# A change to a kernel

A Trainium2 kernel in raw Bass. Each change is traced through the code before it is run; then its result is given, and at the end why.

## The inputs

From the reference program:

~~~python
kernel_name = 'mk_vit_tower_postln_d2_tok_img256_r4_d77a67'
~~~

The reference program's inputs, by name, type and shape:

~~~text
x: float32 [8, 1, 1024, 64]
L0_tok_d_gamma_batched: float32 [1024, 1024]
L0_tok_Wq: float32 [64, 64]
L0_tok_bq: float32 [64]
L0_tok_Wk: float32 [64, 64]
L0_tok_bk: float32 [64]
L0_tok_Wv: float32 [64, 64]
L0_tok_bv: float32 [64]
L0_tok_Wo: float32 [64, 64]
L0_tok_bo: float32 [64]
L0_tok_prelu_a: float32 []
L0_attn_in_proj_w: float32 [256, 64]
L0_attn_conv_w: float32 [128, 1, 4]
L0_attn_conv_b: float32 [128]
L0_attn_sel_w: float32 [48, 128]
L0_attn_dt_w: float32 [128, 16]
L0_attn_dt_b: float32 [128]
L0_attn_A: float32 [128, 16]
L0_attn_D_param: float32 [128]
L0_attn_out_w: float32 [64, 128]
L0_ffn_gate_w: float32 [64, 16]
L0_ffn_gate_b: float32 [16]
L0_ffn_w1: float32 [16, 64, 128]
L0_ffn_w2: float32 [16, 64, 128]
L0_ffn_w3: float32 [16, 128, 64]
L1_attn_w_qkv: float32 [192, 64]
L1_attn_w_proj: float32 [64, 64]
L1_attn_b_proj: float32 [64]
L1_attn_rel_bias: float32 [127]
L1_ffn_route_id: int32 [64]
L1_ffn_Wi: float32 [128, 64]
L1_ffn_bi: float32 [128]
L1_ffn_Wr: float32 [2, 16, 128, 128]
L1_ffn_br: float32 [2, 16, 128]
L1_ffn_Ws: float32 [2, 1, 128, 128]
L1_ffn_bs: float32 [2, 1, 128]
L1_ffn_Wo: float32 [64, 128]
L1_ffn_bo: float32 [64]
~~~

## The kernel

This version passes the check below. Parts that the changes do not touch are left out, as marked.

~~~python
from contextlib import ExitStack
import numpy as np
import concourse.bass as bass
from concourse import mybir
F32 = mybir.dt.float32
BF16 = mybir.dt.bfloat16
I32 = mybir.dt.int32
ALU = mybir.AluOpType
ACT = mybir.ActivationFunctionType
AX = mybir.AxisListType
P = 128
B, T, D = 8, 1024, 64
PAIRS = B // 2
NT = T // P
CH = 512
NC = T // CH
HT = NT // NC
NCH = 256
NN = T // NCH
E = 128
NS = 16
NX = 16
HID = 128
WS, H, HD = 64, 8, 8
NW = T // WS
# ... lines 26 to 31 stand in the diff
OUT_STEPS = [range(OUT_DONE[j], OUT_DONE[j + 1]) for j in range(STEPS)]
MIDDLE_LATE = 3
LOW_LATE = (5, 7)
# ... lines 35 to 38 left out
K_SPLIT = 3
EPS = 1e-5
SUM_STEPS = 6
# ... lines 42 to 50 stand in the diff
    logit_ps=1, x_high=NN, x_rest=NN, x_low=1, x_split=1, x_copied=1, x_third=4, top_diff=1, top_silu=1,
    gates_ready=1, gatesT_ps=1, gates_hi=1, gates_split=1,
    hh_ps=4 * NX, silu_ready=4 * NX, hidden=4 * NX, expert_ps=4 * NX, gate_ps=4 * NX, gate_sb=4 * NX, gated=4 * NX,
# ... lines 54 to 58 left out
    l1_first=NC, l1_second=NC,
    r_ready=2 * NC, squared=4 * NN, var_ps=4 * NN, rstd=4 * NN, h_ready=4 * NN,
)
def build_tower(nc, i, out):
    with ExitStack() as ctx:
        def sb(name, shape, dt=F32):
            return ctx.enter_context(nc.sbuf_tensor(name, shape, dt))
        sem = {n: ctx.enter_context(nc.semaphore(n)) for n in PER}
# ... lines 67 to 71 left out
        decay_loaded = [ctx.enter_context(nc.semaphore(f"decay_loaded{s}")) for s in range(NT)]
# ... lines 73 to 75 left out
        padded = ctx.enter_context(nc.semaphore("padded"))
        conv_folded = ctx.enter_context(nc.semaphore("conv_folded"))
# ... lines 78 to 81 left out
        act_chain = ctx.enter_context(nc.semaphore("act_chain"))
        pair_done = ctx.enter_context(nc.semaphore("pair_done"))
        decayT = sb("decayT", [P, NT, T])
        wq_bd = sb("wq_bd", [P, P])
        wk_bd = sb("wk_bd", [P, P])
        wvo_bd = sb("wvo_bd", [P, P])
        wvT = sb("wvT", [D, D])
# ... lines 89 to 96 stand in the diff
        w_dt = sb("w_dt", [P, E])
        gate_bd = sb("gate_bd", [P, 2 * NX])
        w_a = sb("w_a", [P, 2, NX, HID], BF16)
# ... lines 100 to 113 left out
        route = sb("route", [1, B * NT], I32)
# ... lines 115 to 120 left out
        def v(name, k=0):
            return vec[:, VEC[name] + k:VEC[name] + k + 1]
        vo_row = sb("vo_row", [P, P])
        gate_row = rows[:, 0:NX]
# ... lines 125 to 138 stand in the diff
        dt = steps[:, 0:2 * T].rearrange("p (g t) -> p g t", g=2)
# ... lines 140 to 146 stand in the diff
        table = work[:, 0:LAYERS * NX * WCOL].rearrange("p (l e c) -> p l e c", l=LAYERS, e=NX)
        wsT = scratch[:, 6, 0:LAYERS * HID].rearrange("p (l c) -> p l c", l=LAYERS)
        in_src = scratch[:, 10, 0:E]
        out_sum = scratch[:, 7, 0:(NX + 4) * D // 2].rearrange("p (a b) -> p a b", a=NX + 4)
        w12 = [scratch[:, 4:6], scratch[:, 8:10]]
        x_a = xc[:, 0, :].bitcast(BF16).rearrange("p (g t) -> p g t", g=2)
        x_b = xc[:, 1, :].bitcast(BF16).rearrange("p (g t) -> p g t", g=2)
        x_part = zs[:, 0, :].bitcast(BF16).rearrange("p (k t) -> p k t", k=2)
        x_left = zs[:, 1, :]
        logits, logits2, hit, pick1, pick2, gates = [
            scratch[:, 8 + k // 4, (k % 4) * 256:(k % 4 + 1) * 256].rearrange("p (g e) -> p g e", e=NX)
            for k in range(6)]
        m1 = sb("m1", [P, NT * 2])
        m2 = sb("m2", [P, NT * 2])
        mo = sb("mo", [P, NT * 2])
        g1 = sb("g1", [P, NT * 2])
        g2 = sb("g2", [P, NT * 2])
        gates4 = scratch[:, 10, :].rearrange("p (t r x) -> p t r x", t=NT, r=4)
        gatesT = scratch[:, 11, 0:CH].bitcast(BF16)
        gates_left = scratch[:, 1, :]
        vb = sb("vb", [P, NW, H // 2, 2, 2, HD + 1])
        qb = scratch[:, 8:10].rearrange("p a (w q) -> p (a w) q", q=P)
        rmax = sb("rmax", [P, 2, H])
        rsum = sb("rsum", [P, 2, H])
        ps = ctx.enter_context(nc.psum_tensor("ps", [P, 8, CH], F32))
        def banks(k, n=2):
            return ps[:, k:k + n, :].rearrange("p a b -> p (a b)")
# ... lines 174 to 213 left out
        def norm_chunk(bank, c):
            return banks(bank)[:, c * NCH:(c + 1) * NCH]
# ... lines 216 to 220 left out
        def at(pair, name, n):
            return pair * PER[name] + n
# ... lines 223 to 227 left out
        def _(sp):
# ... lines 229 to 234 left out
                sp.dma_start(dst, src).then_inc(mix_loaded, 16)
            sp.dma_start(xT[:, :], i["x_first"]).then_inc(sem["x_loaded"], 16)
            sp.wait_ge(zeroed, 2)
# ... lines 238 to 244 stand in the diff
                (aq_bd[0:D, 0:D], i["aqT"]), (aq_bd[D:P, D:P], i["aqT"]),
                (ak_bd[0:D, 0:D], i["akT"]), (ak_bd[D:P, D:P], i["akT"]),
                (av_bd[0:D, 0:D], i["avT"]), (av_bd[D:P, D:P], i["avT"]),
# ... lines 248 to 252 left out
            def move(pair, more):
                sp.wait_ge(sem["h_ready"], at(pair, "h_ready", NN))
                sp.wait_ge(sem["stored"], 16)
                if more:
                    sp.dma_start(xT[:, :], i["x_next"][:, bass.ts(pair, T)]).then_inc(sem["x_loaded"], 16)
                for g in range(2):
                    for j in range(NT):
                        expert = sp.value_load(route[:, bass.ds(pair * (2 * NT) + (g * NT + j), 1)],
# ... lines 261 to 265 left out
                sp.dma_start(out[:, bass.ts(pair, T)], h[4][:, :]).then_inc(sem["stored"], 16)
# ... lines 267 to 271 left out
        def _(pool):
            pool.memset(wq_bd[:, :], 0.0)
            pool.memset(wk_bd[:, :], 0.0)
            pool.memset(wvo_bd[:, :], 0.0).then_inc(zeroed, 1)
            pool.memset(gate_bd[:, :], 0.0)
            pool.memset(aq_bd[:, :], 0.0)
# ... lines 278 to 287 stand in the diff
                pool.tensor_tensor(wsT[:, l, :], wsT[:, l, :], ident, ALU.add).then_inc(shared_ready, 1)
            pool.wait_ge(mix_loaded, 16 * MIX_LOADS)
            pool.wait_ge(shared_ready, LAYERS)
            for l in range(LAYERS):
                t = table[:, l, :, 0:HID]
                pool.tensor_tensor(t, t, wsT[:, l, :].unsqueeze(1).to_broadcast([P, NX, HID]), ALU.add)
# ... lines 294 to 302 stand in the diff
            for k in range(1, SUM_STEPS):
                half //= 2
                pool.wait_ge(out_centred, k)
                pool.tensor_tensor(out_sum[:, :, 0:half], out_sum[:, :, 0:half], out_sum[:, :, half:2 * half],
                                   ALU.add).then_inc(out_centred, 1)
            pool.wait_ge(out_centred, SUM_STEPS)
            pool.tensor_scalar(out_sum[:, :, 0], out_sum[:, :, 0], 1.0 / D, 1.0, ALU.mult, ALU.mult)\
                .then_inc(out_centred, 1)
            pool.wait_ge(out_centred, SUM_STEPS + 1)
            pool.tensor_tensor(to_model[:, :, :], to_model[:, :, :],
                               out_sum[:, :, 0:1].to_broadcast([P, NX + 4, D]),
# ... lines 314 to 316 left out
            for m in range(2):
                w = w12[m].rearrange("p a b -> p (a b)").rearrange("p (e c) -> p e c", e=NX)
                left = scratch[:, 10:12].rearrange("p a b -> p (a b)").rearrange("p (e c) -> p e c", e=NX)
                pool.tensor_scalar(w_a[:, m], w, 1.0, 1.0, ALU.mult, ALU.mult).then_inc(w12_split, 1)
# ... lines 321 to 323 left out
                pool.tensor_scalar(w_b[:, m], left, 1.0, 1.0, ALU.mult, ALU.mult).then_inc(w12_split, 1)
                pool.wait_ge(w12_split, 5 * m + 3)
                pool.tensor_tensor(w_c[0][0:D, m], left[0:D], w_b[0:D, m], ALU.subtract)
                pool.tensor_scalar(w_c[1][0:D, m], w_a[0:D, m], 1.0, 1.0, ALU.mult, ALU.mult).then_inc(w12_split, 1)
                pool.wait_ge(w12_split, 5 * m + 4)
                pool.tensor_tensor(w_c[1][D:P, m], left[D:P], w_b[D:P, m], ALU.subtract)
                pool.tensor_scalar(w_c[0][D:P, m], w_a[D:P, m], 1.0, 1.0, ALU.mult, ALU.mult).then_inc(w12_split, 1)
                pool.wait_ge(w12_split, 5 * m + 5)
            with pool.Fori(0, PAIRS) as pair:
                for g in range(2):
                    for n in range(NS):
                        k = g * NS + n
                        if k in U_LATE:
# ... lines 337 to 339 left out
                            pool.tensor_tensor(u[:, 1, cols], dt[:, 1, cols], xc[:, 1, cols],
                                               ALU.mult).then_inc(sem["u_late"], 1)
# ... lines 342 to 345 left out
                        if k < 2 * NS - 1:
                            pool.tensor_tensor(hc_slot(k), hs_slot(k), c_slot(k), ALU.mult).then_inc(sem["hc_ready"], 1)
                for c in range(NC):
                    cols = slice(c * CH, (c + 1) * CH)
                    pool.tensor_tensor(hc_slot(k)[:, cols], hs_slot(k)[:, cols], c_slot(k)[:, cols],
                                       ALU.mult).then_inc(sem["hc_ready"], 1)
                pool.wait_ge(sem["x_low"], at(pair, "x_low", 1))
                for c in range(NC):
                    cols = slice(c * CH, (c + 1) * CH)
                    for g in range(2):
                        own, other = slice(D * g, D * g + D), slice(D * (1 - g), D * (1 - g) + D)
# ... lines 357 to 361 left out
                for j in range(2 * NX - 2):
# ... lines 363 to 366 left out
                    pool.tensor_tensor(acc[:, cols], gated_out(j), acc[:, cols] if j >= 2 else h[1][:, cols],
                                       ALU.add).then_inc(sem["summed"], 2)
# ... lines 369 to 378 left out
        def _(pe):
# ... lines 380 to 382 left out
            pe.matmul(ps[:, 5, 0:D], v("bv")[0:D].to_broadcast([D, P]), wo_tok[:, :], start=True, stop=True)
            pe.matmul(ps[:, 6, 0:2], centre, vec[:, VEC["b_proj"]:VEC["b_proj"] + 2], start=True, stop=True)
            pe.matmul(ps[:, 7, 0:E], sel_dt[:, :], dt_wT[:, :], start=True, stop=True).then_inc(fold_ps, 1)
            with pe.Fori(0, PAIRS) as pair:
                mm = pe.matmul
                def norm(k):
                    for c in range(NN):
                        pe.wait_ge(sem["squared"], at(pair, "squared", NN * k + c + 1))
                        mm(ps[:, VAR_BANKS[k][c], 0:NCH], average, sq[:, c * NCH:(c + 1) * NCH], start=True, stop=True)\
                            .then_inc(sem["var_ps"], 1)
                pe.wait_ge(sem["x_loaded"], at(pair, "x_loaded", 16))
                for c in range(NC):
                    mm(ps[:, c, :], wq_bd[:, :], xT[:, c * CH:(c + 1) * CH], start=True, stop=True)\
                        .then_inc(sem["q_ps"], 1)
                pe.wait_ge(pair_done, pair + 1)
                for c in range(NC):
                    mm(ps[:, 2 + c, :], wk_bd[:, :], xT[:, c * CH:(c + 1) * CH], start=True, stop=True)\
                        .then_inc(sem["k_ps"], 1)
                pe.wait_ge(fold_sb, 1)
                for t in range(NT):
                    m = mm(ps[:, 6 + t // 4, (t % 4) * P:(t % 4 + 1) * P], xT[:, t * P:(t + 1) * P], wvo_bd[:, :],
# ... lines 404 to 451 stand in the diff
                    for c in range(NC):
                        m = mm(ps[:, DT_BANK[g] + c, :], w_dt[:, :], xc[:, g, c * CH:(c + 1) * CH],
                               start=True, stop=True)
                    m.then_inc(sem["dt_ps"], 1)
                def spread_b(k):
                    g, n = divmod(k, NS)
                    pe.wait_ge(sem["sel_split"], at(pair, "sel_split", 1 + NC * g))
# ... lines 459 to 461 left out
                    for c in range(NC):
                        m = mm(ps[:, 2 * (k % 2) + c, :], pick[:, n:n + 1].to_broadcast([P, P]),
                               bc[:, g, c * CH:(c + 1) * CH], start=True, stop=True)
                    m.then_inc(sem["b_ps"], 1)
                def spread_c(k):
                    g, n = divmod(k, NS)
# ... lines 468 to 471 left out
                    for c in range(NC):
                        m = mm(ps[:, 4 + c, :], pick[:, NS + n:NS + n + 1].to_broadcast([P, P]),
                               bc[:, g, c * CH:(c + 1) * CH], start=True, stop=True)
                    m.then_inc(sem["c_ps"], 1)
                def sum_states(k):
                    g, n = divmod(k, NS)
                    pe.wait_ge(sem["hc_ready"], at(pair, "hc_ready", k + 1))
                    if n == 0:
                        pe.wait_ge(sem["sel_read"], at(pair, "sel_read", 2))
# ... lines 481 to 655 left out
                for c in range(NC):
                    pe.wait_ge(sem["l1_first"], at(pair, "l1_first", c + 1))
# ... lines 658 to 664 left out
        def _(act):
# ... lines 666 to 678 left out
            act.activation(w_dt[:, :], ps[:, 7, 0:E], ACT.Copy).then_inc(fold_sb, 1)
            with act.Fori(0, PAIRS) as pair:
# ... lines 681 to 683 left out
                def norm(k):
                    for c in range(NN):
# ... lines 686 to 691 left out
                        act.activation(sq[:, c * NCH:(c + 1) * NCH], res_chunk(k, c), ACT.Square,
                                       bias=res_bias(k) if k >= 2 else 0.0).then_inc(sem["squared"], 1)
                    before = count[0]
                    for c in range(NN + 1):
                        if c < NN:
                            act.wait_ge(sem["var_ps"], at(pair, "var_ps", NN * k + c + 1))
                            act.activation(rs[:, c * NCH:(c + 1) * NCH], ps[:, VAR_BANKS[k][c], 0:NCH], ACT.Ln,
                                           bias=v("eps")).then_inc(act_chain, 1)
                        if c:
                            cols = slice((c - 1) * NCH, c * NCH)
                            act.wait_ge(act_chain, pair * per + before + c)
                            act.activation(rs[:, cols], rs[:, cols], ACT.Exp, scale=-0.5).then_inc(sem["rstd"], 1)
                    count[0] += NN
# ... lines 705 to 726 stand in the diff
                    act.wait_ge(sem["sel_ps"], at(pair, "sel_ps", g + 1))
                    act.activation(bc[:, g, :], banks(SEL_BANK[g]), ACT.Copy).then_inc(sem["sel_hi"], 1)
                def dt_above(g):
                    act.wait_ge(sem["dt_ps"], at(pair, "dt_ps", g + 1))
                    act.activation(dt_pos(g), banks(DT_BANK[g]), ACT.Relu, bias=v("dt_b"))
                def dt_size(g):
                    act.activation(dt_neg(g), banks(DT_BANK[g]), ACT.Abs, bias=v("dt_b")).then_inc(sem["dt_read"], 1)
# ... lines 734 to 736 left out
                def log_dt(g):
                    act.wait_ge(sem["dt_exp"], at(pair, "dt_exp", g + 1))
                    act.activation(dt_neg(g), dt_neg(g), ACT.Ln, bias=v("one")).then_inc(sem["dt_ln"], 1)
# ... lines 740 to 746 left out
                def copy_c(k):
# ... lines 748 to 750 left out
                    act.activation(c_slot(k), banks(4), ACT.Copy).then_inc(sem["c_sb"], 1)
# ... lines 752 to 763 left out
                for k in range(2, 2 * NS):
# ... lines 765 to 769 left out
                    if k == NS + 2:
                        act.wait_ge(sem["y_summed"], at(pair, "y_summed", NS))
                        act.activation(y_sum, banks(6), ACT.Copy).then_inc(sem["y_copied"], 1)
# ... lines 773 to 776 left out
                for g in range(2):
                    own = slice(D * g, D * g + D)
# ... lines 779 to 781 left out
                for g in range(2):
                    own, other = slice(D * g, D * g + D), slice(D * (1 - g), D * (1 - g) + D)
                    m = act.activation(x_a[other, g, cols], x_left[own, cols], ACT.Copy)
                m.then_inc(sem["x_copied"], 1)
                for j in range(STEPS):
                    if j == LEAD - 1:
                        act.wait_ge(sem["gatesT_ps"], at(pair, "gatesT_ps", 1))
                        act.activation(gatesT, banks(6), ACT.Copy).then_inc(sem["gates_hi"], 1)
                    for k in (2 * j, 2 * j + 1) if j < 2 * NX else ():
# ... lines 791 to 795 left out
                        if k == 0:
                            act.wait_ge(sem["top_diff"], at(pair, "top_diff", 1))
                            act.activation(g2[:, :], g1[:, :], ACT.Silu).then_inc(sem["top_silu"], 1)
# ... lines 799 to 805 left out
                def q_blocks(c):
                    act.wait_ge(sem["aq_ps"], at(pair, "aq_ps", c + 1))
                    for g in range(2):
                        half = slice(D * g, D * g + D)
# ... lines 810 to 843 left out
                for c in range(NC):
                    act.wait_ge(sem["f_in_ps"], at(pair, "f_in_ps", 2 * c + 1))
                    act.activation(ffn_in(0, 0)[:, c * CH:(c + 1) * CH], ps[:, c, :], ACT.Relu, bias=v("bi"))\
                       .then_inc(sem["f0_first"], 1)
                for l in range(LAYERS):
                    name = "l0_ps" if l == 0 else "l1_ps"
                    for c in range(NC):
                        act.wait_ge(sem[name], at(pair, name, 2 * c + 1))
                        for t in range(c * HT, (c + 1) * HT):
                            m = act.activation(ffn_in(l + 1, 0)[:, t * P:(t + 1) * P],
                                               ps[:, (4 if l == 0 else 0) + c, (t % HT) * P:(t % HT + 1) * P],
                                               ACT.Relu, bias=w_ring[:, l, 0, t, HID:HID + 1])
                        m.then_inc(sem["l0_first" if l == 0 else "l1_first"], 1)
                norm(3)
# ... lines 858 to 870 stand in the diff
                count, per = [0], DVE_CHAIN
                def then(ins):
                    link(dve, dve_chain, per, pair, count, ins)
                def norm(k):
                    for c in range(NN):
                        cols = slice(c * NCH, (c + 1) * NCH)
                        r = res_chunk(k, c)
                        dve.wait_ge(sem["rstd"], at(pair, "rstd", NN * k + c + 1))
                        if k >= 2:
                            dve.scalar_tensor_tensor(out=h[k + 1][:, cols], in0=r, scalar=res_bias(k), in1=rs[:, cols],
                                                     op0=ALU.add, op1=ALU.mult).then_inc(sem["h_ready"], 1)
                        else:
                            dve.tensor_tensor(h[k + 1][:, cols], r, rs[:, cols], ALU.mult)\
# ... lines 884 to 893 left out
                def rest(c):
                    cols = slice(c * NCH, (c + 1) * NCH)
                    dve.wait_ge(sem["x_high"], at(pair, "x_high", c + 1))
                    dve.tensor_tensor(x_left[:, cols], h[1][:, cols], x_part[:, 0, cols],
# ... lines 898 to 946 stand in the diff
                    dve.wait_ge(sem["sel_hi"], at(pair, "sel_hi", g + 1))
                    dve.tensor_tensor(rest_of(g)[D:P], banks(SEL_BANK[g])[D:P], bc[D:P, g, :], ALU.subtract)\
                       .then_inc(sem["sel_read"], 1)
                def split_middle(g):
                    dve.wait_ge(sem["sel_read"], at(pair, "sel_read", g + 1))
                    then(dve.tensor_copy(bc[D:P, g, :], rest_of(g)[D:P]))
                def split_low(g, cols):
                    dve.tensor_tensor(bc[96:P, g, cols], rest_of(g)[96:P, cols], bc[96:P, g, cols], ALU.subtract)\
                       .then_inc(sem["sel_split"], 1)
# ... lines 956 to 959 left out
                split_low(0, slice(0, T))
                dve.wait_ge(sem["dt_ln"], at(pair, "dt_ln", 1))
                dve.tensor_tensor(dt[:, 0, :], dt_pos(0), dt_neg(0), ALU.add).then_inc(sem["dt_ready"], 1)
                dve.wait_ge(sem["dt_ready"], at(pair, "dt_ready", 1))
                dve.tensor_tensor(u[:, 0, :], dt[:, 0, :], xc[:, 0, :], ALU.mult).then_inc(sem["u_ready"], 1)
# ... lines 965 to 973 left out
                def scan(k):
# ... lines 975 to 978 left out
                    dve.tensor_tensor_scan(hs_slot(k), dA_slot(k), dbu_slot(k), 0.0,
                                           ALU.mult, ALU.add).then_inc(sem["scanned"], 1)
# ... lines 981 to 984 left out
                for k in range(1, 2 * NS):
# ... lines 986 to 993 left out
                    if k in DT_LATE:
# ... lines 995 to 997 left out
                        dve.tensor_tensor(dt[:, 1, cols], dt_pos(1)[:, cols], dt_neg(1)[:, cols],
                                          ALU.add).then_inc(sem["dt_late"], 1)
# ... lines 1000 to 1003 left out
                        dve.scalar_tensor_tensor(out=u[:, 0, cols], in0=xc[:, 0, cols], scalar=v("D"),
                                                 in1=y_sum[:, cols], op0=ALU.mult, op1=ALU.add)\
# ... lines 1006 to 1012 left out
                for c in range(NC):
                    cols = slice(c * CH, (c + 1) * CH)
                    dve.wait_ge(sem["y_summed"], at(pair, "y_summed", 2 * NS + c))
                    dve.scalar_tensor_tensor(out=u[:, 1, cols], in0=xc[:, 1, cols], scalar=v("D"),
                                             in1=ps[:, 6 + c, :], op0=ALU.mult, op1=ALU.add).then_inc(sem["y_read"], 1)
# ... lines 1018 to 1023 left out
                for g in range(2):
                    own, other = slice(D * g, D * g + D), slice(D * (1 - g), D * (1 - g) + D)
# ... lines 1026 to 1029 left out
                def multiply(k):
# ... lines 1031 to 1033 left out
                    dve.tensor_tensor(hidden_slot(k), scratch[:, 0, (k % 2) * CH:(k % 2 + 1) * CH], ps[:, 2 + k % 2, :],
                                      ALU.mult).then_inc(sem["hidden"], 1)
# ... lines 1036 to 1069 left out
                dve.tensor_copy(gates4, gates[:, :, :].rearrange("p (t g) e -> p t (g e)", g=2).unsqueeze(2)
                                .to_broadcast([P, NT, 4, 2 * NX])).then_inc(sem["gates_ready"], 1)
# ... lines 1072 to 1080 left out
                def gate(j):
# ... lines 1082 to 1085 left out
                    dve.tensor_tensor(gated_out(j), gate_slot(j), ps[:, 4 + j % 2, :],
                                      ALU.mult).then_inc(sem["gated"], 2)
                    if j >= 2 * NX - 2:
                        dve.wait_ge(sem["gated"], at(pair, "gated", 2 * (j + 1)))
                        dve.wait_ge(sem["summed"], at(pair, "summed", 2 * j))
                        half = acc[:, (j % 2) * CH:(j % 2 + 1) * CH]
                        dve.tensor_tensor(half, gated_out(j), half, ALU.add).then_inc(sem["summed"], 2)
# ... lines 1093 to 1102 left out
                def k_blocks(c):
                    dve.wait_ge(sem["k_copied"], at(pair, "k_copied", c + 1))
                    for hh in range(K_SPLIT, H):
                        dve.tensor_scalar(kb[:, NW // NC * c:NW // NC * (c + 1), hh, :],
                                          k_sb[:, c * CH:(c + 1) * CH].rearrange("p (a b) -> p a b", b=WS),
                                          head_mask[:, hh:hh + 1], None, ALU.mult).then_inc(sem["k_blocks_dve"], 1)
                k_blocks(0)
                def att_norm(m_):
# ... lines 1111 to 1114 left out
                    for g in range(2):
                        half = slice(D * g, D * g + D)
# ... lines 1117 to 1119 left out
                    for g in range(2):
                        half = slice(D * g, D * g + D)
# ... lines 1122 to 1125 left out
                for s in range(NW + 4):
# ... lines 1127 to 1138 left out
                    if s == 1:
                        dve.wait_ge(sem["av_ps"], at(pair, "av_ps", 2))
                        av = banks(4).rearrange("p (w g hp d) -> p w g hp d", w=NW, g=2, hp=H // 2)
                        for a in range(2):
                            half = slice(D * a, D * a + D)
                            for g in range(2):
                                dve.tensor_copy(vb[half, :, :, g, a, 0:HD], av[half, :, g, :, :]).then_inc(sem["v_blocks"], 1)
# ... lines 1146 to 1148 left out
                for c in range(NC):
                    dve.wait_ge(sem["f_in_ps"], at(pair, "f_in_ps", 2 * c + 2))
                    dve.tensor_scalar(ffn_in(0, 1)[:, c * CH:(c + 1) * CH], ps[:, 2 + c, :], v("bi"), 0.0,
                                      ALU.add, ALU.max).then_inc(sem["f0_second"], 1)
                for l in range(LAYERS):
                    name = "l0_ps" if l == 0 else "l1_ps"
                    for c in range(NC):
                        dve.wait_ge(sem[name], at(pair, name, 2 * c + 2))
                        for t in range(c * HT, (c + 1) * HT):
                            m = dve.tensor_scalar(ffn_in(l + 1, 1)[:, t * P:(t + 1) * P],
# ... lines 1159 to 1166 stand in the diff
MIX_LOADS = 11
LOADS = 23
ACT_CHAIN = 16
DVE_CHAIN = 31
def kernel(**a):
    import ml_dtypes
    import numpy as _np
# ... lines 1174 to 1176 left out
    a = {k: _np.asarray(x) for k, x in a.items()}
    f32 = _np.float32
    def col(x):
        x = x.reshape(-1)
        return _np.concatenate([x] * (P // x.size)).reshape(P, 1)
    vecs = dict(
        bq=col(a["L0_tok_bq"]), bk=col(a["L0_tok_bk"]), bv=col(a["L0_tok_bv"]),
        prelu=_np.broadcast_to(a["L0_tok_prelu_a"], (P, 1)), bo_tok=col(a["L0_tok_bo"]),
        conv_b=col(a["L0_attn_conv_b"]), dt_b=col(a["L0_attn_dt_b"]), A=a["L0_attn_A"], D=col(a["L0_attn_D_param"]),
        b_proj=col(a["L1_attn_b_proj"]), bo=col(a["L1_ffn_bo"]), bi=col(a["L1_ffn_bi"]),
        bs=a["L1_ffn_bs"].reshape(LAYERS, HID).T, eps=_np.full((P, 1), EPS, f32), one=_np.ones((P, 1), f32),
# ... lines 1188 to 1192 left out
    windows = _np.lib.stride_tricks.sliding_window_view(a["L1_attn_rel_bias"], WS)[::-1]
    rows = _np.concatenate([
        _np.broadcast_to(a["L0_ffn_gate_b"], (P, NX)),
        _np.concatenate([windows, windows])], axis=1)
    part = _np.arange(P)
    same = (part[:, None] // D == part[None, :] // D).astype(f32)
    head = (part[:, None] % D // HD == _np.arange(H)[None, :]).astype(f32)
    consts = _np.concatenate([
        _np.eye(P, dtype=f32), _np.eye(P, dtype=f32) - same / D, same / D, head,
        _np.broadcast_to(NX - _np.arange(NX, dtype=f32), (P, NX))], axis=1)
    pick = _np.zeros((P, 2 * NS), ml_dtypes.bfloat16)
    for q in (0, 2, 3):
# ... lines 1205 to 1215 stand in the diff
    br = a["L1_ffn_br"].transpose(2, 0, 1)[..., None]
    xT = a["x"].reshape(2, PAIRS, T, D).transpose(0, 3, 1, 2).reshape(P, PAIRS * T)
    arrays = dict(
        x_first=xT[:, 0:T], x_next=xT[:, T:],
        decayT=a["L0_tok_d_gamma_batched"].T.reshape(NT, P, T).transpose(1, 0, 2),
        wq=a["L0_tok_Wq"], wk=a["L0_tok_Wk"], wvT=a["L0_tok_Wv"].T, wo_tok=a["L0_tok_Wo"],
        vec=_np.concatenate(columns, axis=1), rows=rows, consts=consts, pick=pick,
        taps=taps, in_xT=in_projT[:, 0:E],
        in_zT=in_projT[:, E:], selT=_np.concatenate([sel[NS:]] * 4).T, sel_dt=sel[:NS],
        dt_wT=a["L0_attn_dt_w"].T, out_wT=a["L0_attn_out_w"].T, gate_w=a["L0_ffn_gate_w"],
        w1=a["L0_ffn_w1"].transpose(1, 0, 2).reshape(D, 2, T), w2=a["L0_ffn_w2"].transpose(1, 0, 2).reshape(D, 2, T),
        w3=a["L0_ffn_w3"].transpose(1, 0, 2),
        aqT=qkv[0:D].T, akT=qkv[D:2 * D].T, avT=qkv[2 * D:3 * D].T, projT=a["L1_attn_w_proj"].T,
        fiT=a["L1_ffn_Wi"].T, foT=a["L1_ffn_Wo"].T, wsT=a["L1_ffn_Ws"].reshape(LAYERS, HID, HID).transpose(2, 0, 1),
        table=_np.concatenate([wr, br], axis=3), route=a["L1_ffn_route_id"].reshape(2, PAIRS, NT)
        .transpose(1, 0, 2).reshape(1, B * NT),
# ... lines 1232 to 1234 left out
    for name, x in arrays.items():
        x = _np.ascontiguousarray(x)
# ... lines 1237 to 1244 left out
~~~

## The check

Each version is built for the chip and then run in the instruction-level simulator with its race detector on. The run must end, and the outputs must be finite and agree with the reference within bounds. A version can fail by a data race, a semaphore race, a deadlock, NaN or inf, wrong values, a read of memory that it has not written, or a refusal by the build. The simulator fills memory that was never written with NaN and refuses most reads of bytes that still belong to an earlier tile.

## Change 1, to the kernel above

~~~diff
--- before.py
+++ after.py
@@ -26,6 +26,10 @@
 LAYERS = 2
 LEAD = 5
 HIDDEN_RING = 2 * LEAD + 2
+UNITS = NC * NT
+UNIT_BANK = (0, 2, 6)
+PAD = 4
+LAGS = 4
 CATCH_UP = (2 * NX - 6, 2 * NX - 4, 2 * NX - 2)
 STEPS = 2 * NX + LEAD - len(CATCH_UP)
 OUT_DONE = [max(0, j - LEAD) + sum(x < j for x in CATCH_UP) for j in range(STEPS + 1)]
@@ -42,9 +46,9 @@
 WCOL = HID + 1
 PER = dict(
     x_loaded=16, w_routed=16 * LAYERS * 2 * NT, stored=16,
-    q_ps=NC, k_ps=NC, vw_ps=2, qk_sb=2 * NC, k_late=NC, k_zero=2, vw_sb=2, scores=2 * NT, masked=2 * NT, retained=2 * NT * NC,
-    y_pos=2 * NC, y_neg=2 * NC, h0_ready=2 * NC, taps_ready=4,
-    xin_ps=2, z_ps=2, z_ready=2, xc_ready=2, sel_ps=2, dt_ps=2, sel_hi=2, sel_read=2, sel_split=1 + NC,
+    q_ps=NC, k_ps=NC, vw_ps=2, q_sb=NC, k_tok_sb=NC, vw_sb=2, scores=UNITS, masked=UNITS, retained=UNITS,
+    y_pos=NC, y_neg=NC, h0_ready=NC,
+    xin_ps=NC, z_ps=NC, z_ready=2 * NC, xc_ready=2 * NC, sel_ps=2, dt_ps=2, sel_hi=2, sel_read=2, sel_split=1 + NC,
     dt_read=2, dt_exp=2, dt_ln=2, dt_ready=1, dt_late=NN, u_ready=1, u_late=NN,
     b_ps=2 * NS, c_ps=2 * NS, dA_ready=2 * NS, c_sb=2 * NS, dbu_ready=2 * NS, scanned=2 * NS, hc_ready=2 * NS + 1,
     y_summed=2 * NS + 1, y_copied=1, y_read=2 * NC, gated_y=2 * NC,
@@ -89,8 +93,8 @@
         wo_tok = sb("wo_tok", [D, D])
         vec = sb("vec", [P, i["vec"].shape[1]])
         rows = sb("rows", [P, i["rows"].shape[1]])
-        in_z = sb("in_z", [P, 2, E])
-        in_x = sb("in_x", [P, 2, 2, E])
+        in_z = sb("in_z", [P, E])
+        in_x = sb("in_x", [P, LAGS, E])
         selT = sb("selT", [P, P])
         sel_dt = sb("sel_dt", [NS, E])
         dt_wT = sb("dt_wT", [NS, E])
@@ -125,14 +129,14 @@
         rel_row = rows[:, NX:NX + WS]
         bc = sb("bc", [P, 2, T], BF16)
         xT = bc[:, :, :].bitcast(F32).rearrange("p a b -> p (a b)")
-        even, odd = sb("h_even", [P, T]), sb("h_odd", [P, T])
+        padded_even, odd = sb("h_even", [P, PAD + T]), sb("h_odd", [P, T])
+        even = padded_even[:, PAD:PAD + T]
         h = [even, odd, even, odd, even]
         work = sb("work", [P, 4 * T + 32])
         y_sum = work[:, 0:T]
         k_sb = work[:, 0:T]
         sq, rs = [work[:, k * T:(k + 1) * T] for k in (1, 2)]
         acc = work[:, 3 * T:4 * T]
-        taps = sb("taps", [P, 2, T + 3])
         xc = sb("xc", [P, 2, T])
         zs = sb("zs", [P, 2, T])
         steps = sb("steps", [P, LAYERS * 2 * NT * WCOL])
@@ -140,7 +144,7 @@
         u = steps[:, 2 * T:4 * T].rearrange("p (g t) -> p g t", g=2)
         scratch = sb("scratch", [P, 12, T])
         q_tok = steps[:, 0:T]
-        k_tok = [steps[:, (1 + g) * T:(2 + g) * T] for g in range(2)]
+        k_tok = steps[:, T:2 * T]
         vw = xc[:, 0, :].rearrange("p (a b) -> p a b", a=NT)
         y_pos, y_neg = zs[:, 0, :], zs[:, 1, :]
         w_ring = steps[:, :].rearrange("p (l g t c) -> p l g t c", l=LAYERS, g=2, t=NT)
@@ -238,7 +242,7 @@
             for s in range(NT):
                 sp.dma_start(decayT[:, s, :], i["decayT"][:, s, :]).then_inc(decay_loaded[s], 16)
             for dst, src in [
-                (in_src[0:D, :], i["in_xT"]), (in_src[D:P, :], i["in_xT"]), (in_x[:, :, :, :], i["taps"]), (in_z[0:D, 0, :], i["in_zT"]), (in_z[D:P, 1, :], i["in_zT"]), (selT[:, :], i["selT"]),
+                (in_src[0:D, :], i["in_xT"]), (in_src[D:P, :], i["in_xT"]), (in_x[:, :, :], i["taps"]), (in_z[0:D, :], i["in_zT"]), (in_z[D:P, :], i["in_zT"]), (selT[:, :], i["selT"]),
                 (pick[:, :], i["pick"]), (out_wT, i["out_wT"]), (w3, i["w3"]),
                 (foT, i["foT"]), (fiT[0:D, 0, :], i["fiT"]), (fiT[D:P, 1, :], i["fiT"]),
                 (gate_bd[0:D, 0:NX], i["gate_w"]), (gate_bd[D:P, NX:2 * NX], i["gate_w"]),
@@ -278,10 +282,9 @@
             pool.memset(ak_bd[:, :], 0.0)
             pool.memset(av_bd[:, :], 0.0)
             pool.memset(projT, 0.0)
-            pool.memset(in_z[:, :, :], 0.0)
             pool.memset(fiT[:, :, :], 0.0).then_inc(zeroed, 1)
             pool.memset(vb[:, :, :, :, :, :], 0.0)
-            pool.memset(taps[:, :, :], 0.0).then_inc(padded, 1)
+            pool.memset(padded_even[:, 0:PAD], 0.0).then_inc(padded, 1)
             pool.wait_ge(table_loaded, 16 * 2)
             pool.wait_ge(mix_loaded, 16 * MIX_LOADS)
             for l in range(LAYERS):
@@ -294,9 +297,8 @@
                 t = table[:, l, :, HID]
                 pool.tensor_scalar(t, t, v("bs", l), None, ALU.add).then_inc(table_ready, 1)
             pool.wait_ge(loaded, 16 * LOADS)
-            pool.tensor_tensor(in_x[:, :, :, :].rearrange("p a b e -> p (a b) e"),
-                               in_x[:, :, :, :].rearrange("p a b e -> p (a b) e"),
-                               in_src[:, :].unsqueeze(1).to_broadcast([P, 4, E]), ALU.mult).then_inc(conv_folded, 1)
+            pool.tensor_tensor(in_x[:, :, :], in_x[:, :, :],
+                               in_src[:, :].unsqueeze(1).to_broadcast([P, LAGS, E]), ALU.mult).then_inc(conv_folded, 1)
             half = D // 2
             pool.tensor_tensor(out_sum, to_model[:, :, 0:half], to_model[:, :, half:D],
                                ALU.add).then_inc(out_centred, 1)
@@ -404,48 +406,53 @@
                            start=True, stop=True)
                     if t % 4 == 3:
                         m.then_inc(sem["vw_ps"], 1)
-                def scores(k):
-                    g, s = divmod(k, NT)
-                    pe.wait_ge(sem["qk_sb"], at(pair, "qk_sb", 2 * NC))
-                    pe.wait_ge(sem["k_late"], at(pair, "k_late", NC))
-                    pe.wait_ge(sem["k_zero"], at(pair, "k_zero", 2))
-                    if k >= 2:
-                        pe.wait_ge(sem["masked"], at(pair, "masked", k - 1))
-                    for c in range(NC):
-                        m = mm(ps[:, 2 * (k % 2) + c, :], k_tok[g][:, s * P:(s + 1) * P],
-                               q_tok[:, c * CH:(c + 1) * CH], start=True, stop=True)
+                def scores(n):
+                    c, s = divmod(n, NT)
+                    pe.wait_ge(sem["q_sb"], at(pair, "q_sb", c + 1))
+                    pe.wait_ge(sem["k_tok_sb"], at(pair, "k_tok_sb", NC if n else 1))
+                    if n == 2:
+                        pe.wait_ge(sem["vw_sb"], at(pair, "vw_sb", 2))
+                    if n >= 3:
+                        pe.wait_ge(sem["masked"], at(pair, "masked", n - 2))
+                    for g in range(2):
+                        half = slice(D * g, D * g + D)
+                        m = mm(ps[:, UNIT_BANK[n % 3] + g, :], k_tok[half, s * P:(s + 1) * P],
+                               q_tok[half, c * CH:(c + 1) * CH], start=True, stop=True)
                     m.then_inc(sem["scores"], 1)
                 scores(0)
-                for k in range(2 * NT):
-                    g, s = divmod(k, NT)
-                    half = slice(D * g, D * g + D)
-                    if k + 1 < 2 * NT:
-                        scores(k + 1)
-                    pe.wait_ge(sem["masked"], at(pair, "masked", k + 1))
+                scores(1)
+                for n in range(UNITS):
+                    c, s = divmod(n, NT)
+                    if n + 2 < UNITS:
+                        scores(n + 2)
+                    pe.wait_ge(sem["masked"], at(pair, "masked", n + 1))
                     pe.wait_ge(sem["vw_sb"], at(pair, "vw_sb", 2))
-                    for c in range(NC):
-                        m = mm(ps[half, 4 + c, :], vw[:, s, half], scratch[:, k % 4, c * CH:(c + 1) * CH],
+                    for g in range(2):
+                        half = slice(D * g, D * g + D)
+                        m = mm(ps[half, 4 + c, :], vw[:, s, half], scratch[:, n % 4, g * CH:(g + 1) * CH],
                                start=(s == 0), stop=(s == NT - 1))
-                        m.then_inc(sem["retained"], 1)
+                    m.then_inc(sem["retained"], 1)
                 pe.wait_ge(loaded, 16 * LOADS)
                 pe.wait_ge(conv_folded, 1)
-                for g in range(2):
-                    pe.wait_ge(sem["taps_ready"], at(pair, "taps_ready", 2 * g + 2))
-                    for c in range(NC):
-                        for lag in range(2):
-                            m = mm(ps[:, 2 * g + c, :], in_x[:, g, lag, :],
-                                   taps[:, g, c * CH + 3 - 2 * lag:c * CH + 3 - 2 * lag + CH],
-                                   start=(lag == 0), stop=(lag == 1))
+                pe.wait_ge(padded, 1)
+                for c in range(NC):
+                    pe.wait_ge(sem["h0_ready"], at(pair, "h0_ready", c + 1))
+                    for lag in range(LAGS):
+                        for g in range(2):
+                            half = slice(D * g, D * g + D)
+                            m = mm(ps[:, 2 * g + c, :], in_x[half, lag, :],
+                                   padded_even[half, PAD + c * CH - lag:PAD + c * CH - lag + CH],
+                                   start=(lag == 0), stop=(lag == LAGS - 1))
                     m.then_inc(sem["xin_ps"], 1)
-                    pe.wait_ge(sem["h0_ready"], at(pair, "h0_ready", 2 * NC))
-                    for c in range(NC):
-                        m = mm(ps[:, 4 + 2 * g + c, :], in_z[:, g, :], h[0][:, c * CH:(c + 1) * CH],
+                    for g in range(2):
+                        half = slice(D * g, D * g + D)
+                        m = mm(ps[:, 4 + 2 * g + c, :], in_z[half, :], h[0][half, c * CH:(c + 1) * CH],
                                start=True, stop=True)
                     m.then_inc(sem["z_ps"], 1)
                 for g in range(2):
-                    pe.wait_ge(sem["xc_ready"], at(pair, "xc_ready", 2))
+                    pe.wait_ge(sem["xc_ready"], at(pair, "xc_ready", 2 * NC))
                     if g:
-                        pe.wait_ge(sem["z_ready"], at(pair, "z_ready", 2))
+                        pe.wait_ge(sem["z_ready"], at(pair, "z_ready", 2 * NC))
                     for c in range(NC):
                         m = mm(ps[:, SEL_BANK[g] + c, :], selT[:, :], xc[:, g, c * CH:(c + 1) * CH], start=True, stop=True)
                     m.then_inc(sem["sel_ps"], 1)
@@ -705,22 +712,20 @@
                 for c in range(NC):
                     act.wait_ge(sem["q_ps"], at(pair, "q_ps", c + 1))
                     act.activation(q_tok[:, c * CH:(c + 1) * CH], ps[:, c, :], ACT.Identity, bias=v("bq"))\
-                       .then_inc(sem["qk_sb"], 1)
-                for c in range(NC):
-                    act.wait_ge(sem["k_ps"], at(pair, "k_ps", c + 1))
-                    act.activation(k_tok[0][0:D, c * CH:(c + 1) * CH], ps[0:D, 2 + c, :], ACT.Identity, bias=v("bk")[0:D])\
-                       .then_inc(sem["qk_sb"], 1)
-                for g in range(2):
-                    half = slice(D * g, D * g + D)
-                    for c in range(NC):
-                        act.wait_ge(sem["retained"], at(pair, "retained", NC * ((g + 1) * NT - 1) + c + 1))
-                        act.activation(y_pos[half, c * CH:(c + 1) * CH], ps[half, 4 + c, :], ACT.Relu,
-                                       bias=v("bo_tok")[half]).then_inc(sem["y_pos"], 1)
-                for g in range(2):
-                    act.wait_ge(sem["xin_ps"], at(pair, "xin_ps", g + 1))
-                    act.activation(xc[:, g, :], banks(2 * g), ACT.Silu, bias=v("conv_b")).then_inc(sem["xc_ready"], 1)
-                    act.wait_ge(sem["z_ps"], at(pair, "z_ps", g + 1))
-                    act.activation(zs[:, g, :], banks(4 + 2 * g), ACT.Silu).then_inc(sem["z_ready"], 1)
+                       .then_inc(sem["q_sb"], 1)
+                for c in range(NC):
+                    act.wait_ge(sem["retained"], at(pair, "retained", NT * (c + 1)))
+                    act.activation(y_pos[:, c * CH:(c + 1) * CH], ps[:, 4 + c, :], ACT.Relu,
+                                   bias=v("bo_tok")).then_inc(sem["y_pos"], 1)
+                for c in range(NC):
+                    cols = slice(c * CH, (c + 1) * CH)
+                    act.wait_ge(sem["xin_ps"], at(pair, "xin_ps", c + 1))
+                    for g in range(2):
+                        act.activation(xc[:, g, cols], ps[:, 2 * g + c, :], ACT.Silu, bias=v("conv_b"))\
+                           .then_inc(sem["xc_ready"], 1)
+                    act.wait_ge(sem["z_ps"], at(pair, "z_ps", c + 1))
+                    for g in range(2):
+                        act.activation(zs[:, g, cols], ps[:, 4 + 2 * g + c, :], ACT.Silu).then_inc(sem["z_ready"], 1)
                 act.preload_act_table_set("natural_log_exp_and_others")
                 act.wait_ge(w12_split, 10)
                 def first_parts(g):
@@ -858,13 +863,9 @@
                 assert count[0] == per, count[0]
         @block.vector
         def _(dve):
-            def clear_k():
-                for g in range(2):
-                    dve.memset(k_tok[g][D * (1 - g):D * (1 - g) + D, :], 0.0).then_inc(sem["k_zero"], 1)
             dve.wait_ge(padded, 1)
             for a in range(2):
                 dve.memset(vb[D * a:D * a + D, :, :, :, a, HD:HD + 1], 1.0)
-            clear_k()
             dve.memset(m1[:, :], 0.0).then_inc(pair_done, 1)
             dve.wait_ge(mix_loaded, 16 * MIX_LOADS)
             with dve.Fori(0, PAIRS) as pair:
@@ -898,49 +899,37 @@
                                       ALU.subtract).then_inc(sem["x_rest"], 1)
                 for c in range(NC):
                     dve.wait_ge(sem["k_ps"], at(pair, "k_ps", c + 1))
-                    dve.tensor_scalar(k_tok[1][D:P, c * CH:(c + 1) * CH], ps[D:P, 2 + c, :], v("bk")[D:P], None,
-                                      ALU.add).then_inc(sem["k_late"], 1)
+                    dve.tensor_scalar(k_tok[:, c * CH:(c + 1) * CH], ps[:, 2 + c, :], v("bk"), None,
+                                      ALU.add).then_inc(sem["k_tok_sb"], 1)
                 for c in range(2):
                     dve.wait_ge(sem["vw_ps"], at(pair, "vw_ps", c + 1))
                     dve.tensor_tensor(vw[:, 4 * c:4 * c + 4, :], ps[:, 6 + c, :].rearrange("p (a b) -> p a b", a=4),
                                       vo_row[:, :].unsqueeze(1).to_broadcast([P, 4, P]), ALU.add)\
                        .then_inc(sem["vw_sb"], 1)
-                def shrink(g, c):
-                    half = slice(D * g, D * g + D)
+                def shrink(c):
                     cols = slice(c * CH, (c + 1) * CH)
-                    dve.wait_ge(sem["y_pos"], at(pair, "y_pos", NC * g + c + 1))
-                    dve.tensor_scalar(y_neg[half, cols], ps[half, 4 + c, :], v("bo_tok")[half], 0.0,
+                    dve.wait_ge(sem["y_pos"], at(pair, "y_pos", c + 1))
+                    dve.tensor_scalar(y_neg[:, cols], ps[:, 4 + c, :], v("bo_tok"), 0.0,
                                       ALU.add, ALU.min).then_inc(sem["y_neg"], 1)
-                    dve.wait_ge(sem["y_neg"], at(pair, "y_neg", NC * g + c + 1))
-                    if g == 0 and c == 0:
+                    dve.wait_ge(sem["y_neg"], at(pair, "y_neg", c + 1))
+                    if c == 0:
                         dve.wait_ge(sem["stored"], at(pair, "stored", 16))
-                    dve.scalar_tensor_tensor(out=h[0][half, cols], in0=y_neg[half, cols], scalar=v("prelu")[half],
-                                             in1=y_pos[half, cols], op0=ALU.mult, op1=ALU.add)\
+                    dve.scalar_tensor_tensor(out=h[0][:, cols], in0=y_neg[:, cols], scalar=v("prelu"),
+                                             in1=y_pos[:, cols], op0=ALU.mult, op1=ALU.add)\
                        .then_inc(sem["h0_ready"], 1)
-                def taps_now(g):
-                    own = slice(D * g, D * g + D)
-                    dve.wait_ge(sem["h0_ready"], at(pair, "h0_ready", NC * (g + 1)))
-                    dve.tensor_copy(taps[own, g, 3:3 + T], h[0][own, :]).then_inc(sem["taps_ready"], 1)
-                def taps_before(g):
-                    own, other = slice(D * g, D * g + D), slice(D * (1 - g), D * (1 - g) + D)
-                    dve.tensor_copy(taps[other, g, 4:3 + T], h[0][own, 0:T - 1]).then_inc(sem["taps_ready"], 1)
-                for k in range(2 * NT):
-                    dve.wait_ge(decay_loaded[k % NT], 16)
-                    dve.wait_ge(sem["scores"], at(pair, "scores", k + 1))
-                    if k in (NT + 2, NT + 4):
-                        shrink(0, (k - NT - 2) // 2)
-                    if k == NT + 6:
-                        taps_now(0)
-                    if k == NT + 7:
-                        taps_before(0)
-                    if k >= 4:
-                        dve.wait_ge(sem["retained"], at(pair, "retained", NC * (k - 3)))
-                    dve.tensor_tensor(scratch[:, k % 4], banks(2 * (k % 2)), decayT[:, k % NT, :], ALU.mult)\
-                       .then_inc(sem["masked"], 1)
-                for c in range(NC):
-                    shrink(1, c)
-                taps_now(1)
-                taps_before(1)
+                for n in range(UNITS):
+                    c, s = divmod(n, NT)
+                    dve.wait_ge(decay_loaded[s], 16)
+                    dve.wait_ge(sem["scores"], at(pair, "scores", n + 1))
+                    if n == NT + 4:
+                        shrink(0)
+                    if n >= 4:
+                        dve.wait_ge(sem["retained"], at(pair, "retained", n - 3))
+                    b = UNIT_BANK[n % 3]
+                    dve.tensor_tensor(scratch[:, n % 4].rearrange("p (g t) -> p g t", g=2), ps[:, b:b + 2, :],
+                                      decayT[:, s, c * CH:(c + 1) * CH].unsqueeze(1).to_broadcast([P, 2, CH]),
+                                      ALU.mult).then_inc(sem["masked"], 1)
+                shrink(1)
                 def rest_of(g):
                     return scratch[:, 6] if g == 0 else y_sum
                 def sel_rest(g):
@@ -1159,8 +1148,6 @@
                                                   ps[:, (6 if l == 0 else 2) + c, (t % HT) * P:(t % HT + 1) * P],
                                                   w_ring[:, l, 1, t, HID:HID + 1], 0.0, ALU.add, ALU.max)
                         m.then_inc(sem["l0_second" if l == 0 else "l1_second"], 1)
-                dve.wait_ge(sem["l1_first"], at(pair, "l1_first", NC))
-                clear_k()
                 norm(3)
                 dve.memset(m1[:, :], 0.0).then_inc(pair_done, 1)
                 assert count[0] == per, count[0]
@@ -1205,11 +1192,7 @@
         pick[32 * q + _np.arange(2 * NS), _np.arange(2 * NS)] = 1
     in_projT = a["L0_attn_in_proj_w"].T
     conv_w = a["L0_attn_conv_w"].reshape(E, 4)
-    taps = _np.empty((P, 2, 2, E), f32)
-    for g in range(2):
-        for lag in range(2):
-            taps[D * g:D * g + D, g, lag] = conv_w[:, 3 - 2 * lag]
-            taps[D * (1 - g):D * (1 - g) + D, g, lag] = conv_w[:, 2 - 2 * lag]
+    taps = _np.broadcast_to(conv_w.T[::-1], (P, LAGS, E))
     sel = a["L0_attn_sel_w"]
     qkv = a["L1_attn_w_qkv"]
     wr = a["L1_ffn_Wr"].transpose(3, 0, 1, 2)
~~~

### Trace

1. Hunks in order.
- Constants: UNITS = 2·8 = 16, UNIT_BANK = (0, 2, 6), PAD = 4, LAGS = 4.
- PER: `q_sb` 2, `k_tok_sb` 2, `scores`/`masked`/`retained` 16, y counts 2, `xin_ps`/`z_ps` 2, `z_ready`/`xc_ready` 4; `qk_sb`, `k_late`, `k_zero`, `taps_ready` go.
- Buffers: `in_z` [P,E], `in_x` [P,4,E], `padded_even` [P,4+T] with `even` a view, `taps` buffer removed, `k_tok` one tile at steps[T:2T].
- SP: the load list keeps the same number of entries.
- Pool: pad memset, fold into `in_x`.
- PE: scores by unit (chunk c, source tile s), retained, four-lag convolution, z.
- ACT: q, y_pos, xc, zs by chunk; k copies removed.
- DVE: full-width k copy, shrink(c), mask per unit; `clear_k` removed at start and end.
- Host: `taps` is the reversed `conv_w.T`, broadcast.

2. PSUM ownership at the start of a pair. q matmuls write `ps[:, c, :]`, banks 0 and 1; k writes banks 2 and 3; vw writes banks 6 and 7. ACT reads bank 0 then bank 1, each read incrementing `q_sb`. DVE reads banks 2 and 3 (`k_tok_sb`) and then 6 and 7 (`vw_sb`).

3. Trip scores(0): c = 0, s = 0. The waits are `q_sb` ≥ 1 and `k_tok_sb` ≥ 1 (`NC if n else 1`); no `vw_sb` or `masked` wait applies. The loop over g writes `ps[:, UNIT_BANK[0] + g, :]`, that is bank 0 and bank 1. Is bank 1 free? It holds q chunk 1, which ACT reads with `act.activation(q_tok[:, c * CH:(c + 1) * CH], ps[:, c, :], ...)` at c = 1, bringing `q_sb` to 2. The wait asks for 1, which covers only the read of bank 0.

4. Does something else order that read before the write? `k_tok_sb` ≥ 1 comes from DVE after `k_ps` ≥ 1, which PE itself incremented; the printed DVE lines from there contain no ACT dependency on `q_sb`. `pair_done` and `fold_sb` are met before ACT's q reads of this pair (`fold_sb` is incremented before the ACT loop). The k and vw matmuls wait for nothing from ACT's second copy. So PE's matmul into bank 1 and ACT's read of bank 1 are unordered. The old code waited for `qk_sb` ≥ 2·NC = 4, which included both q copies; that wait has gone. The Trainium skill's PSUM page says that a TensorE write and a ScalarE read of one bank and quadrant need a semaphore between them, even at different addresses.

5. Could timing make it harmless? ACT's copy probably finishes while PE runs the k and vw matmuls, so values would likely be right. The conflict is still unordered, and the race detector judges ordering.

6. scores(1): banks 2 and 3, `k_tok_sb` ≥ 2 covers both k reads. scores(2): banks 6 and 7, `vw_sb` ≥ 2 covers both. scores(3): banks 0 and 1 with `masked` ≥ 1, the reader of unit 0. scores(8): c = 1, `q_sb` ≥ 2, `masked` ≥ 6 covers unit 5 in the same banks 6, 7. scores(15): `masked` ≥ 13, unit 12. Apart from ACT's read of bank 1 found in step 3, which scores(3) does not wait for either, these close.

7. Row tiles: g = 0 uses partitions 0–63 of both operands and g = 1 uses 64–127, each into a different bank, so two row tiles never share one. In retained, the full contraction goes to `ps[half, 4 + c, :]`, two column tiles in distinct quadrants; `start=(s == 0)` clears only the quadrants written. This closes.

8. Mask: DVE at n ≥ 4 waits `retained` ≥ n−3, so slot n%4 was consumed by unit n−4. At n = 12, shrink(0) needs `y_pos` 1, hence `retained` 8, hence `masked` 8, already given at n = 7. No cycle. The operands are [P,2,CH] with one PSUM input and a broadcast decay slice, which is legal.

9. shrink(c) reads bank 4+c after ACT's read through `y_pos`. Unit 8 onward writes bank 5 only, so bank 4 is stable. z then rewrites bank 4+c after `h0_ready` c+1. Bank 6+c is free after `masked` 16. xin uses banks 0–3, likewise after `masked` 16.

10. Convolution: chunk 0, lag 3 starts at column 1 of `padded_even`, inside the pad, zeroed and ordered by `pe.wait_ge(padded, 1)`. Chunk 1 at lag 3 reads three columns of chunk 0, ready at `h0_ready` 1. Weight at lag j is `conv_w[:, 3 - j]`, the causal order. ACT overwrites vw in xc only after `xin_ps`, which follows all retained matmuls. The y_pos bytes in zs are read before `h0_ready` c+1, and z follows that.

11. Removed blocks. `clear_k` needed zero halves for a 128-row contraction; now `half` selects the rows, so no zeros are read. Its `l1_first` wait protected steps: the next `k_tok` write on DVE follows norm(3)'s `rstd` waits, which follow ACT's bias reads in program order on ACT's strict FIFO. `in_z` needs no zeros since both halves are loaded and read by half. Space falls: `taps` loses over 8 KiB per partition against 16 added bytes of pad.

12. Weighing: the single fault is the missing wait for the second q copy before scores(0) writes bank 1. It is unordered on every pair whatever the schedule, and it is met at the first unit. No deadlock or uninitialised read was found in the printed lines. The forecast is a data race reported on PSUM bank 1 between the PE matmul and the ACT activation.

Verdict before the run: it fails with a data race (chance of passing: 7 in 100).

### Result

The version failed with a data race.

~~~text
PsumBankConflict: PSUM bank conflict (core 0): PE WRITE(ps) and the earlier Activation READ(ps) both use PSUM bank 1, partitions 0-31, and nothing orders them: the earlier instruction is Activation instruction #14 and engine PE is only synchronized with Activation instructions through #13.
Prior Instruction I-3541 : ACT Activation wait:S[q_ps]>=R[Activation_tmp_3538] out=[dt.float32@steps_set+512:[[4128, 128], [1, 512]]] in=[dt.float32@ps_set+512:[[4096, 128], [1, 512]], dt.float32@vec_set:[[31, 128], [1, 1]], 1, 0] func=ActivationFunctionType.Identity  update:S[q_sb]++1
Current Instruction I-1450 :  PE Matmult out=[dt.float32@ps_set+512:[[4096, 128], [1, 512]]] in=[dt.float32@steps_set+264192:[[4128, 64], [1, 512]], dt.float32@steps_set+265216:[[4128, 64], [1, 128]]] start_tensor_calc=True stop_tensor_calc=True tile_size=(64, 128) tile_position=(64, 0)  update:S[scores]++1
~~~

## Trying a fix

Steps 3 and 4 found this fault. Activation #14, I-3541, is the second q copy, reading `ps_set+512`, bank 1; PE's I-1450 is the g = 1 matmul of scores(0), synchronized only through #13. The wait must count both copies, NC.

~~~diff
--- before.py
+++ after.py
@@ -409,5 +409,5 @@
                 def scores(n):
                     c, s = divmod(n, NT)
-                    pe.wait_ge(sem["q_sb"], at(pair, "q_sb", c + 1))
+                    pe.wait_ge(sem["q_sb"], at(pair, "q_sb", NC))
                     pe.wait_ge(sem["k_tok_sb"], at(pair, "k_tok_sb", NC if n else 1))
                     if n == 2:
~~~

With `q_sb` at NC, both ACT reads of banks 0 and 1 precede the first scores matmul. PER holds `q_sb` = NC and ACT increments it twice per pair, needing only `q_ps`, so no cycle arises. Units 1 and 2 already wait for both k and both vw reads; units from 3 on wait for `masked`. No space changes. The remaining risk lies in left-out lines on renamed counts or later bank users that the early stop hid. Chance of passing: 85 in 100.

The patched version passed the check.

The patched version passed, so no second fault that the check sees lay behind the first; it was not run on a chip. The patch cures the fault. It gives up only a possible overlap: in `scores(0)` the g = 0 matmul, which writes bank 0, could still start at `q_sb` 1 if the wait for NC stood before the g = 1 matmul. No run tested that placement. For `scores(8)` the count is unchanged.

## Why change 1 failed

The deciding rule is on the Trainium skill's PSUM page, and the simulator's check enforces it: accesses by two engines to one bank and quadrant must be ordered. Before the change, the wait on `qk_sb` for 2·NC protected these lines. That page says the hardware does not arbitrate, and that colliding accesses raise an error and can return wrong data; whether these two would overlap on a chip was not tried.

The trace in hindsight. The forecast before the run was right. Steps 3 and 4 decided it, and the message bears them out.

Step 11's ordering of `k_tok` after ACT's bias reads rests on printed lines: `norm(3)`, whose `rstd` increments DVE awaits, follows the loop that reads the biases. Step 4's claim that the k and vw matmuls wait for nothing from ACT's second copy also rests on printed PE lines. Step 4 is wrong that `pair_done` is met before ACT's q reads: nothing printed orders DVE's increment of it against those reads, and they may come first. Its conclusion stands, since that increment does not wait for the second q copy. The patched version supports the closings in steps 6 to 10 in simulation only.

To carry over. When a loop is reordered so that one matmul unit spans two PSUM banks, check that each bank's earlier reads and writes by another engine are ordered before the unit, as well as the wait for the operands. A count that is enough for the data read may be one short for the bank overwritten.
